# A change to a kernel

A Trainium2 kernel in raw Bass. Each change is traced through the code before it is run; then its result is given, and at the end why.

## The inputs

From the reference program:

~~~python
kernel_name = 'mk_flamingo_gated_d1_seqx_r8_ee8fb1'
~~~

The reference program's inputs, by name, type and shape:

~~~text
x: float32 [16, 128, 256]
ctx_1024: float32 [16, 128, 128]
g_xattn: float32 [1]
g_ffn: float32 [1]
L0_xattn_Wq: float32 [256, 256]
L0_xattn_bq: float32 [256]
L0_xattn_Wk: float32 [128, 256]
L0_xattn_bk: float32 [256]
L0_xattn_Wv: float32 [128, 256]
L0_xattn_bv: float32 [256]
L0_xattn_Wkv_dca: float32 [128, 512]
L0_xattn_bkv_dca: float32 [512]
L0_xattn_qn_w: float32 [16]
L0_xattn_qn_b: float32 [16]
L0_xattn_kn_w: float32 [16]
L0_xattn_kn_b: float32 [16]
L0_xattn_kn_dca_w: float32 [16]
L0_xattn_kn_dca_b: float32 [16]
L0_xattn_Wo: float32 [256, 256]
L0_xattn_bo: float32 [256]
L0_ffn_positions: int32 [2, 128]
L0_ffn_ln1_w: float32 [256]
L0_ffn_ln2_w: float32 [256]
L0_ffn_q_w: float32 [3072, 256]
L0_ffn_kv_w: float32 [4160, 256]
L0_ffn_o_w: float32 [256, 2048]
L0_ffn_gate_w: float32 [16, 256]
L0_ffn_w1: float32 [16, 352, 256]
L0_ffn_w2: float32 [16, 256, 176]
L0_ffn_sh_gu_w: float32 [704, 256]
L0_ffn_sh_down_w: float32 [256, 352]
~~~

## The kernel

This version passes the check below. Parts that the changes do not touch are left out, as marked.

~~~python
from contextlib import ExitStack
import numpy as np
import concourse.bass as bass
from concourse import mybir
from concourse.alu_op_type import AluOpType as ALU
ACT = mybir.ActivationFunctionType
AX = mybir.AxisListType
F32, F16, BF16 = mybir.dt.float32, mybir.dt.float16, mybir.dt.bfloat16
U32, I32 = mybir.dt.uint32, mybir.dt.int32
P = 128
NB, S, D = 16, 128, 256
KC = D // P
# ... lines 13 to 15 left out
XH, XD = 16, 16
DCA = 16
MAIN = S - DCA
NH, QHD, HD = 16, 192, 128
# ... lines 20 to 27 left out
WS = 64.0
PS = 256.0
WA = 2048
NQ = 4
QH = XH // NQ
PERIODS = GB + 1
SLOTS = NC // PERIODS
# ... lines 35 to 42 stand in the diff
    assert WALL % UNITS == 0
    with ExitStack() as ctx:
        def sb(name, shape, dt):
            return ctx.enter_context(nc.sbuf_tensor(name, shape, dt))
        sems = {}
        def sem(name):
            if name not in sems:
                sems[name] = ctx.enter_context(nc.semaphore(name))
            return sems[name]
# ... lines 52 to 59 stand in the diff
        def prime(eng, name):
            for s, by in primed.items():
                if by == name:
                    eng.sem_inc(sem(s), PRIMED)
        def seen(name, n):
            assert name in primed
            return sem(name), n + PRIMED
        whi = sb("whi", [P, WALL], F16)
        wlo = sb("wlo", [P, WALL], F16)
# ... lines 69 to 75 stand in the diff
        y_t = sb("y_t", [P, S], F32)
        x1 = sb("x1", [P, GB, D], F32)
        ysp = sb("ysp", [P, 4, S], F16)
        wT = sb("wT", [P, T], F16)
        sm = sb("sm", [P, 256], F32)
# ... lines 81 to 88 stand in the diff
            return ar[:, a:a + n].bitcast(F16)
        def bank16(b, n=1):
# ... lines 91 to 96 stand in the diff
        me_t, me_p = words(3072, 512), words(3584, 512)
        me_hl = halves(4096, 512).rearrange("p (l t) -> p l t", l=2)
        stage = [words(1024, UW), words(1024 + UW, UW)]
        stage_a = words(1024, WA)
        assert 1024 + max(2 * UW, WA) <= 4608
        A0 = 4608
# ... lines 103 to 105 left out
        phl = halves(A0 + 3584, 512).rearrange("p (l j k) -> p l j k", l=2, j=GB)
        pT = halves(A0 + 4096, 512).rearrange("p (l j k) -> p l j k", l=2, j=GB)
        oT = halves(A0 + 4608, 512).rearrange("p (l j k) -> p l j k", l=2, j=GB)
        wcat = halves(A0 + 2048, 256).rearrange("p (j c) -> p j c", j=GB)
# ... lines 110 to 115 left out
        sq = words(A0, 512).rearrange("p (h d) -> p h d", d=XD)
        cat = halves(A0, 1024).rearrange("p (h a b d) -> p h a b d", a=2, b=2, d=XD)
        catf = halves(A0, 1024)
# ... lines 119 to 133 stand in the diff
        rve4, rrs4 = sm[:, 44:48], sm[:, 48:52]
        mx4, nm4, es4, er4, eq4 = (sm[:, 52 + 4 * n:56 + 4 * n] for n in range(5))
        a_st, a_mv, a_ve, a_rs = sm[:, 72:78], sm[:, 78:80], sm[:, 80:81], sm[:, 81:82]
# ... lines 137 to 144 stand in the diff
        rt_8 = rt[:, 384:416].rearrange("p (j k) -> p j k", j=GB)
        rt_ix = rt[:, 416:448].bitcast(U32).rearrange("p (j k) -> p j k", j=GB)
        rt_xf = rt[:, 448:464].rearrange("p (j k) -> p j k", j=GB)
        rt_mx, rt_s, rt_r, rt_s2, rt_r2 = (rt[:, 464 + 4 * n:468 + 4 * n] for n in range(5))
        rt_eq = rt[:, 512:768].rearrange("p (j e k) -> p j e k", j=GB, e=NE)
# ... lines 150 to 157 stand in the diff
        def wcol(w, off, n=P):
            return w[:, bass.ds(off, n)]
        x_d = x.rearrange("b s d -> s b d")
        y_d = yT.rearrange("b k s -> k b s")
        out_d = out.rearrange("b s d -> s b d")
# ... lines 163 to 198 stand in the diff
                do(e, "cut", *c)
            if b3:
                third(e, s, *b3, None, False)
# ... lines 202 to 224 left out
        def last_experts(eng, e):
# ... lines 226 to 234 left out
            with eng.Fori(2, NC) as c:
                chunk(c)
# ... lines 237 to 251 stand in the diff
            sp.dma_start(msk[:, :], maskb).then_inc(sem("const_in"), 16)
            sp.dma_start(sl[:, :], sel).then_inc(sem("const_in"), 16)
            for u in range(UNITS):
                sp.wait_ge(sem("stage_cut"), max(u, 1))
                sp.dma_start(stage[u % 2], wall[:, u * UW:(u + 1) * UW]).then_inc(
                    sem(f"stage_in{u % 2}"), 16)
                if u % UPP == UPP - 1 and u // UPP + 1 < GB:
                    b = u // UPP + 1
                    sp.wait_ge(*seen("xa_yl", b))
                    sp.dma_start(y_t[:, :], y_d[:, b, :]).then_inc(sem("y_in"), 16)
            with sp.Fori(0, NG - 1) as g:
                sp.wait_ge(sem("z"), g + 1)
                sp.dma_start(x1[:, :, :], x_d[:, bass.ds((g + 1) * GB, GB), :]).then_inc(sem("x_in"), 16)
# ... lines 265 to 270 left out
            sp.wait_ge(sem("fin"), NG)
            sp.dma_start(out_d[:, (NG - 1) * GB:NG * GB, :], hid).then_inc(sem("out_done"), 16)
            sp.wait_ge(*seen("out_done", 16 * NG))
        @block.tensor
        def _(pe):
            prime(pe, "pe")
            mm = nc.tensor.matmul
            def three(o, l_hi, l_lo, r_hi, r_lo, start, stop):
                mm(o, l_hi, r_hi, start=start, stop=False, skip_group_check=True)
                mm(o, l_hi, r_lo, start=False, stop=False, skip_group_check=True)
                return mm(o, l_lo, r_hi, start=False, stop=stop, skip_group_check=True)
            def turn_rows(b, rows):
# ... lines 283 to 289 stand in the diff
                pe.wait_ge(*seen("xa_ck", i))
                turn_rows(XF, xs).then_inc(sem("xa_xTp"), 1)
# ... lines 292 to 298 left out
            def x1_query(i, j):
# ... lines 300 to 305 left out
            def x1_cat(i, j):
                pe.wait_ge(sem("xa_lo"), i + 1)
                for w, made in enumerate(("xa_catq", "xa_catp")):
                    if w == 1:
# ... lines 310 to 316 stand in the diff
                if q == 0:
                    pe.wait_ge(sem("xa_cq"), i + 1)
# ... lines 319 to 352 stand in the diff
                turn_rows(XP, xc).then_inc(sem("xa_cTp"), 1)
            def x3_project(i, j):
                pe.wait_ge(sem("xa_cT"), i + 1)
                for k in range(KC):
                    w = slice(1536 + k * D, 1536 + (k + 1) * D)
# ... lines 358 to 368 stand in the diff
                pe.wait_ge(*seen(free, n))
                for k in range(KC):
# ... lines 371 to 376 left out
            def up(g, c):
                gate_or_up(g, c, 1, UBK, "me_b", "u_ps")
                pe.wait_ge(*seen("me_v", g * NC + c))
                mm(bank(WBK), wcol(sl, c * P), wT[:, :], start=True, stop=True,
                   skip_group_check=True).then_inc(sem("w_ps"), 1)
            def down(g, c):
# ... lines 383 to 386 left out
                for j in range(GB):
                    o = bank(AB + j // 2)[:, (j % 2) * D:(j % 2 + 1) * D]
                    cc = slice(j * S, (j + 1) * S)
                    last = three(o, me_hl[:, 0, cc], me_hl[:, 1, cc], wcol(whi, off, D),
# ... lines 391 to 398 stand in the diff
                for l in range(2):
                    o = bank16(VB + l).rearrange("p (k j t) -> p k j t", k=KC, j=GB)
# ... lines 401 to 407 stand in the diff
                    off = wh + (w * D + k * P)
                    last = three(bank(QB + w), wcol(whi, off), wcol(wlo, off),
# ... lines 410 to 422 left out
            def scores(it):
# ... lines 424 to 426 left out
                mm(bank(SB_).rearrange("p (j k) -> p j k", j=GB), idb[:, :],
                   msk[:, :].unsqueeze(1).broadcast_to([P, GB, S]), start=True, stop=False,
                   skip_group_check=True)
# ... lines 430 to 434 left out
            def turn_p(it):
                pe.wait_ge(*seen("p_lo", it + 1))
                pe.wait_ge(*seen("pT_sb", it))
# ... lines 438 to 444 stand in the diff
                pe.wait_ge(*seen("o_lo", it))
# ... lines 446 to 457 left out
            def head(g, h, hm, first=False, second=False, last2=0):
# ... lines 459 to 469 left out
                    pe.wait_ge(sem("v_lo"), it + 2)
# ... lines 471 to 478 left out
                pe.wait_ge(sem("v_lo"), g * NH + 1)
# ... lines 480 to 490 left out
            def router(g):
                turn_x(g + 1)
                pe.wait_ge(sem("rms_xT"), g + 1)
                for j in range(GB):
                    for k in range(KC):
# ... lines 496 to 498 left out
                        last = mm(bank(OB)[:, j * NE:(j + 1) * NE], xl, grw[:, 1, k, :], start=False,
                                  stop=k == KC - 1, skip_group_check=True)
# ... lines 501 to 507 stand in the diff
            pe.wait_ge(sem("stage_cut"), 1)
# ... lines 509 to 518 left out
        def _(act):
            prime(act, "act")
            A = nc.scalar.activation
            def x1_norm(i, j):
                act.wait_ge(sem("xa_xn"), i + 1)
                A(xs[:, 0, :], xn, ACT.Copy).then_inc(sem("xa_xh"), 1)
            def x1_turn(i, j):
                act.wait_ge(sem("xa_xTp"), i + 1)
                A(xsT.rearrange("p l k t -> p (l k t)"), bank16(XF)[:, 0:512], ACT.Copy).then_inc(
                    sem("xa_xT"), 1)
            def x1_square(i, j):
                act.wait_ge(sem("xa_qk"), i + 1)
                A(sq, qk, ACT.Square).then_inc(sem("xa_sq"), 1)
            def x1_hi(i, j):
                act.wait_ge(sem("xa_n"), i + 1)
                A(cat[:, 0:16, 0, :, :], qk[:, 0:16, :].unsqueeze(2).broadcast_to([P, 16, 2, XD]), ACT.Copy)
                A(cat[:, 16:32, :, 0, :], qk[:, 16:32, :].unsqueeze(2).broadcast_to([P, 16, 2, XD]),
# ... lines 536 to 569 stand in the diff
                A(xcT.rearrange("p l k t -> p (l k t)"), bank16(XP)[:, 0:512], ACT.Copy).then_inc(
                    sem("xa_cT"), 1)
            def x3_h0(i, j):
                act.wait_ge(sem("xb_z"), i + 1)
                A(zjunk, z, ACT.Square, accum_out=b_ss).then_inc(sem("xb_ss"), 1)
# ... lines 575 to 581 stand in the diff
                    sem("xb_xT"), 1)
            def gate(g, c):
# ... lines 584 to 586 left out
                A(me_t, bank(GBK), ACT.Tanh, scale=0.5 / WS).then_inc(sem("me_t"), 1)
            def cut(g, c):
# ... lines 589 to 591 left out
                A(me_hl[:, 0, :], me_p, ACT.Copy).then_inc(sem("me_hi"), 1)
            def units(us):
                for u in us:
                    act.wait_ge(sem(f"stage_in{u % 2}"), 16 * (u // 2 + 1))
# ... lines 596 to 603 stand in the diff
                A(qkT[:, w, 0, :], bank(QB + w), ACT.Copy, scale=1.0 / WS).then_inc(
                    sem(("q_hi", "k_hi")[w]), 1)
            def hi_v(cnt, par, half):
                act.wait_ge(sem("v_ps"), cnt)
                A(vv[:, par, 0, 2 * half:2 * half + 2, :].rearrange("p j c -> p (j c)"), bank(VB),
                  ACT.Copy, scale=1.0 / WS).then_inc(sem("v_hi"), 1)
            def hi_o(it):
                act.wait_ge(*seen("o_ps", it + 1))
                act.wait_ge(*seen("op_ps", it))
                A(oT[:, 0].rearrange("p j k -> p (j k)"), bank(OB), ACT.Copy,
                  scale=1.0 / PS).then_inc(sem("o_hi"), 1)
            def head(g, h, hm, first=False, last2=0):
# ... lines 616 to 618 left out
                for j in range(GB):
                    last = A(pr[:, j, :], bank(SB_)[:, j * S:(j + 1) * S], ACT.Exp,
                             bias=nm4[:, j:j + 1], scale=QHD ** -0.5, accum_out=es4[:, j:j + 1])
# ... lines 622 to 654 left out
            act.wait_ge(sem("const_in"), 80)
            A(gt[:, 0:2], cs[:, C_GATE:C_GATE + 2], ACT.Tanh).then_inc(sem("gates"), 1)
            A(grw[:, 0].rearrange("p k e -> p (k e)"), cs[:, C_RT:C_RT + KC * NE], ACT.Copy,
              scale=WS).then_inc(sem("gr_hi"), 1)
# ... lines 659 to 671 left out
        def _(pool):
            prime(pool, "pool")
            TT = nc.gpsimd.tensor_tensor
            def rsqrt(out, tmp, in_, scale, eps, w, name, count):
                nc.gpsimd.tensor_scalar(tmp, in_, scale, eps, ALU.mult, ALU.add).then_inc(
                    sem(name + "_ve"), 1)
                pool.wait_ge(sem(name + "_ve"), count)
                TT(out, tmp, mhalf[:, 0:w], ALU.pow).then_inc(sem(name + "_rs"), 1)
            def x1_stats(i, j):
# ... lines 681 to 686 stand in the diff
                nc.gpsimd.tensor_copy(ysp[:, 0, 0:MAIN], y_t[:, 0:MAIN])
                nc.gpsimd.tensor_copy(ysp[:, 2, MAIN:S], y_t[:, MAIN:S]).then_inc(sem("xa_yh"), 1)
                pool.wait_ge(sem("xa_yh"), i + 1)
                TT(ysp[:, 1, 0:MAIN], y_t[:, 0:MAIN], ysp[:, 0, 0:MAIN], ALU.subtract)
                TT(ysp[:, 3, MAIN:S], y_t[:, MAIN:S], ysp[:, 2, MAIN:S],
                   ALU.subtract).then_inc(sem("xa_yl"), 1)
            def x1_turn(i, j):
                pool.wait_ge(sem("xa_xh"), i + 1)
                TT(xs[:, 1, :], xn, xs[:, 0, :], ALU.subtract).then_inc(sem("xa_xl"), 1)
            def x1_scale(i, j):
                v = qk.rearrange("p (w h) d -> p w h d", w=2)
                pool.wait_ge(sem("xa_n1"), i + 1)
                TT(v, v, ln_rows(C_LNW), ALU.mult).then_inc(sem("xa_n2"), 1)
                pool.wait_ge(sem("xa_n2"), i + 1)
                TT(v, v, ln_rows(C_LNB), ALU.add).then_inc(sem("xa_n"), 1)
            def x1_hi(i, j):
                pool.wait_ge(sem("xa_hi"), i + 1)
                TT(cat[:, 0:16, 1, :, :], qk[:, 0:16, :].unsqueeze(2).broadcast_to([P, 16, 2, XD]),
# ... lines 705 to 722 stand in the diff
                rsqrt(rs4[:, j:j + 1], b_ve, mv4[:, j, 1:2], 1.0, 1e-5, 1, "xb", i + 1)
# ... lines 724 to 727 left out
            def x3_split(i, j):
                pool.wait_ge(sem("xb_zh"), i + 1)
                TT(zs[:, 1, :], z, zs[:, 0, :], ALU.subtract).then_inc(sem("xb_zl"), 1)
            def cut(g, c):
# ... lines 732 to 738 stand in the diff
                    it = g * NH + h
                    pool.wait_ge(sem("p_r"), it + 1)
                    TT(pr, pr, eq4.unsqueeze(2).broadcast_to([P, GB, S]), ALU.mult).then_inc(
                        sem("p_n"), 1)
                    pool.wait_ge(sem("p_hi"), it + 1)
                    TT(phl[:, 1], pr, phl[:, 0], ALU.subtract).then_inc(sem("p_lo"), 1)
            def router(g):
# ... lines 746 to 748 left out
                nc.gpsimd.memset(wcat, 0.0).then_inc(sem("zeroed"), 1)
                pool.wait_ge(sem("zeroed"), g + 1)
                apart(pool)
# ... lines 752 to 760 stand in the diff
                attention(g)
# ... lines 762 to 767 left out
        def _(dve):
            prime(dve, "dve")
            V = nc.vector
            STT, TT = V.scalar_tensor_tensor, V.tensor_tensor
            qkf = qk.rearrange("p h d -> p (h d)")
            def x1_stats(i, j):
# ... lines 774 to 779 left out
            def x1_norm(i, j):
                dve.wait_ge(sem("xa_rs"), i + 1)
                dve.wait_ge(*seen("xa_catp", i))
                V.tensor_scalar(xn, x1[:, j, :], a_mv[:, 0:1], a_rs, ALU.subtract, ALU.mult).then_inc(
                    sem("xa_xn"), 1)
            def x1_query(i, j):
                dve.wait_ge(*seen("xa_kvp", i + 1))
                dve.wait_ge(*seen("xa_vl", i))
                STT(vf, bank(XF)[:, 256:512], 1.0 / WS, cs[:, 512:768], ALU.mult, ALU.add).then_inc(
                    sem("xa_v"), 1)
                STT(qkf[:, 256:512], bank(XF)[:, 0:256], 1.0 / WS, cs[:, 256:512], ALU.mult,
                    ALU.add).then_inc(sem("xa_k"), 1)
            def x1_square(i, j):
# ... lines 793 to 846 stand in the diff
                STT(z, bank(XP)[:, 0:D], 1.0 / WS, cs[:, C_BO:C_BO + D], ALU.mult, ALU.add).then_inc(
                    sem("xa_o"), 1)
                dve.wait_ge(*seen("xa_o", i + 1))
                STT(x1[:, j, :], z, gt[:, 0:1], x1[:, j, :], ALU.mult, ALU.add).then_inc(sem("xa_x1"), 1)
            def x3_stats(i, j):
                dve.wait_ge(sem("xa_x1"), i + 1)
                V.bn_stats(st4[:, j, :], x1[:, j, :]).then_inc(sem("xb_st"), 1)
                dve.wait_ge(sem("xb_st"), i + 1)
                apart(dve)
                V.bn_aggr(mv4[:, j, :], st4[:, j, :]).then_inc(sem("xb_mv"), 1)
            def x3_h0(i, j):
# ... lines 858 to 866 left out
            def up(g, c):
# ... lines 868 to 874 left out
                TT(me_p, me_t, bank(WBK), ALU.mult).then_inc(sem("me_v"), 1)
            hf = hid.rearrange("p j d -> p (j d)")
            def finish(g):
                dve.wait_ge(*seen("d_ps", g * NC + NC))
                dve.wait_ge(sem("z"), g + 1)
                STT(hf, bank(AB, 2), gt[:, 2:3], hf, ALU.mult, ALU.add).then_inc(sem("fin"), 1)
            def units(us):
                for u in us:
                    dve.wait_ge(sem("stage_hi"), u + 1)
                    c = slice(u * UW, (u + 1) * UW)
# ... lines 885 to 891 stand in the diff
                dve.wait_ge(sem(("q_hi", "k_hi")[w]), it + 1)
                STT(qkT[:, w, 1, :], bank(QB + w), 1.0 / WS, qkT[:, w, 0, :], ALU.mult,
                    ALU.subtract).then_inc(sem(("q_lo", "k_lo")[w]), 1)
            def lo_v(cnt, par, half):
                dve.wait_ge(sem("v_hi"), cnt)
                js = slice(2 * half, 2 * half + 2)
                STT(vv[:, par, 1, js, :].rearrange("p j c -> p (j c)"), bank(VB), 1.0 / WS,
                    vv[:, par, 0, js, :].rearrange("p j c -> p (j c)"), ALU.mult,
                    ALU.subtract).then_inc(sem("v_lo"), 1)
# ... lines 901 to 909 left out
            def head(g, h, hm, first=False, last2=0):
# ... lines 911 to 949 left out
            def router(g):
# ... lines 951 to 964 left out
                step = [0]
                def link(ins):
                    step[0] += 1
                    ins.then_inc(sem("rt_step"), 1)
                    dve.wait_ge(sem("rt_step"), g * RC + step[0])
                    apart(dve)
# ... lines 971 to 1001 left out
            dve.wait_ge(sem("const_in"), 80)
# ... lines 1003 to 1031 left out
def kernel(x, ctx_1024, g_xattn, g_ffn, L0_xattn_Wq, L0_xattn_bq, L0_xattn_Wk, L0_xattn_bk,
# ... lines 1033 to 1073 left out
    c[:, C_LN2:C_LN2 + D] = f(L0_ffn_ln2_w)
    c[:, C_GATE] = f(g_xattn)[0]
# ... lines 1076 to 1090 stand in the diff
    args = [nc.dram_tensor(n, a.shape, mybir.dt.from_np(a.dtype), kind="ExternalInput").ap()
            for n, a in arrays.items()]
# ... lines 1093 to 1096 left out
~~~

## The check

Each version is built for the chip and then run in the instruction-level simulator with its race detector on. The run must end, and the outputs must be finite and agree with the reference within bounds. A version can fail by a data race, a semaphore race, a deadlock, NaN or inf, wrong values, a read of memory that it has not written, or a refusal by the build. The simulator fills memory that was never written with NaN and refuses most reads of bytes that still belong to an earlier tile.

## Change 1, to the kernel above

~~~diff
--- before.py
+++ after.py
@@ -35,8 +35,8 @@
 UPP = UNITS // GB
 NEWTON = 13
 SEGS = ((0, slice(0, MAIN)), (1, slice(MAIN, S)))
-C_BIAS, C_LNW, C_LNB, C_BO, C_LN1, C_LN2, C_GATE, C_RT, C_IOTA, CWID = (
-    0, 768, 800, 832, 1088, 1344, 1600, 1602, 1634, 1650)
+C_BIAS, C_LNW, C_LNB, C_BO, C_LN1, C_LN2, C_GATE, C_RT, C_IOTA, C_SEG, CWID = (
+    0, 768, 800, 832, 1088, 1344, 1600, 1602, 1634, 1650, 1652)
 PRIMED = 1
 MASKED = -1.0e12
 def build(nc, x, yT, wa, wall, cst, ident, identb, maskb, sel, out):
@@ -52,8 +52,8 @@
         primed = {"p_exp": "act", "pT_sb": "dve", "o_lo": "dve", "me_a": "dve", "me_b": "dve",
                   "me_v": "dve", "p_lo": "pool", "pT_ps": "pe", "op_ps": "pe", "me_lo": "pool",
                   "o_ps": "pe", "d_ps": "pe", "out_done": "sp", "xa_yl": "pool", "xa_kvp": "pe",
-                  "xa_catp": "pe", "xa_ck": "act", "xa_s": "pe", "xa_vl": "pool", "xa_pv": "pe",
-                  "xa_sub": "dve", "xa_pl": "pool", "xa_pTp": "pe", "xa_cl": "dve", "xa_o": "dve",
+                  "xa_catp": "pe", "xa_ck": "act", "xa_sT": "pe", "xa_vl": "dve", "xa_pv": "pe",
+                  "xa_e": "act", "xa_pl": "pool", "xa_mTp": "pe", "xa_cl": "dve", "xa_o": "dve",
                   "xa_cTp": "pe", "xb_tp": "pe", "xb_xT": "act"}
         def apart(eng):
             eng.sem_inc(sem("apart"), 1)
@@ -69,7 +69,7 @@
         wahi = sb("wahi", [P, WA], F16)
         walo = sb("walo", [P, WA], F16)
         cs = sb("cs", [P, CWID], F32)
-        idn = sb("idn", [P, P], F16)
+        idn2 = sb("idn2", [P, 2 * P], F16)
         idb = sb("idb", [P, P], BF16)
         msk = sb("msk", [P, S], BF16)
         sl = sb("sl", [P, NC * P], F16)
@@ -81,8 +81,9 @@
         gt = sb("gt", [P, 3], F32)
         mhalf = sb("mhalf", [P, GB], F32)
         grw = sb("grw", [P, 2, KC, NE], F16)
-        ar = sb("ar", [P, 9984], F32)
+        ar = sb("ar", [P, 10016], F32)
         ps = ctx.enter_context(nc.psum_tensor("ps", [P, 8, 512], F32))
+        idn, seg = idn2[:, 0:P], idn2[:, P:2 * P]
         def words(a, n):
             return ar[:, a:a + n]
         def halves(a, n):
@@ -91,6 +92,9 @@
             return ps[:, b:b + n, :].rearrange("p b w -> p (b w)").bitcast(F16)
         def bank(b, n=1):
             return ps[:, b:b + n, :].rearrange("p b w -> p (b w)")
+        XS, XP, XF = 0, 1, 2
+        SB_, QB, KB, VB, TB, OB, AB = 0, 1, 2, 3, 4, 5, 6
+        GBK, UBK, WBK = 3, 4, 5
         xTn = halves(0, 1024).rearrange("p (l k t) -> p l k t", l=2, k=KC)
         xT = halves(1024, 1024).rearrange("p (l k t) -> p l k t", l=2, k=KC)
         hid = words(2048, 1024).rearrange("p (j d) -> p j d", j=GB)
@@ -119,15 +123,15 @@
         qk = words(A0 + 1024, 512).rearrange("p (h d) -> p h d", d=XD)
         vf = words(A0 + 1536, 256)
         catT = halves(A0 + 1792, 1024).rearrange("p (w h t) -> p w h t", w=2, h=8)
-        vs = halves(A0 + 2816, 256).rearrange("p (l d) -> p l d", l=2)
-        xp = words(A0 + 3072, 512).rearrange("p (h k) -> p h k", h=QH)
-        xphl = halves(A0 + 3584, 512).rearrange("p (l h k) -> p l h k", l=2, h=QH)
-        xpT = halves(A0 + 4096, 512).rearrange("p (l h k) -> p l h k", l=2, h=QH)
-        xc = halves(A0 + 4608, 256).rearrange("p (l d) -> p l d", l=2)
-        xcT = halves(A0 + 4864, 256).rearrange("p (l k t) -> p l k t", l=2, k=KC)
-        zs = halves(A0 + 4864, 256).rearrange("p (l d) -> p l d", l=2)
-        zjunk = words(A0 + 4864, 256)
-        z = words(A0 + 5120, 256)
+        vs = halves(A0 + 2816, 544).rearrange("p (l h s c) -> p l h s c", l=2, h=XH, s=2)
+        xp = words(A0 + 3360, 512)
+        xpT = halves(A0 + 3872, 512).rearrange("p (l h q) -> p l h q", l=2, h=QH)
+        shift = halves(A0 + 4384, 256)
+        xc = halves(A0 + 4640, 256).rearrange("p (l d) -> p l d", l=2)
+        xcT = halves(A0 + 4896, 256).rearrange("p (l k t) -> p l k t", l=2, k=KC)
+        zs = halves(A0 + 4896, 256).rearrange("p (l d) -> p l d", l=2)
+        zjunk = words(A0 + 4896, 256)
+        z = words(A0 + 5152, 256)
         st4 = sm[:, 0:24].rearrange("p (j s) -> p j s", j=GB)
         mv4 = sm[:, 24:32].rearrange("p (j s) -> p j s", j=GB)
         ve4, rs4, ss4 = sm[:, 32:36], sm[:, 36:40], sm[:, 40:44]
@@ -137,8 +141,10 @@
         b_st, b_mv, b_ve, b_rs = sm[:, 82:88], sm[:, 88:90], sm[:, 90:91], sm[:, 91:92]
         b_ss, b_ve2, b_rs2 = sm[:, 92:93], sm[:, 93:94], sm[:, 94:95]
         a_ss, a_v, a_y, a_t = (sm[:, 96 + 32 * n:128 + 32 * n] for n in range(4))
-        a_mx, a_sm, a_r, a_r2 = (sm[:, 224 + 8 * n:232 + 8 * n].rearrange("p (s h) -> p s h", s=2)
-                                 for n in range(4))
+        a_mx, a_r = (sm[:, 224 + 8 * n:232 + 8 * n].rearrange("p (h s) -> p h s", s=2)
+                     for n in range(2))
+        a_mn = sm[:, 240:244].bitcast(F16).rearrange("p (h s) -> p h s", s=2)
+        ln_ps = sm[:, 244:245]
         rt = words(3072, 768)
         rt_l, rt_e, rt_p, rt_m, rt_w, rt_f = (
             rt[:, 64 * n:64 * n + 64].rearrange("p (j e) -> p j e", j=GB) for n in range(6))
@@ -150,8 +156,10 @@
         def context(l, q):
             return xc[:, l, :].rearrange("p (r b d) -> p r b d", b=2, d=XD)[
                 :, 4 * (q // 2):4 * (q // 2) + 4, q % 2, :]
-        def context_ps():
-            return bank(XP)[:, 0:QH * XD].rearrange("p (h d) -> p h d", d=XD)
+        def head_of(q, h):
+            return 2 * (4 * (q // 2) + h) + q % 2
+        ctx_ps = bank(XP)[:, 0:QH * 2 * (XD + 1)].rearrange("p (h s c) -> p h s c", h=QH, s=2)
+        ctx_sum = bank(XP)[:, 256:256 + QH * XD].rearrange("p (h d) -> p h d", d=XD)
         def ln_rows(c):
             return cs[:, c:c + 32].rearrange("p (w d) -> p w d", w=2).unsqueeze(2).broadcast_to(
                 [P, 2, XH, XD])
@@ -163,36 +171,41 @@
         def do(e, name, *args):
             if name in e:
                 e[name](*args)
-        def third(e, s, i, j, n_sub, alpha):
+        def third(e, s, i, j, n_e, alpha):
             if alpha:
                 name = ("x3_turn_c", "x3_x1", "x3_h0", "x3_split", "x3_turn")[s]
             else:
                 name = ("x3_project", "x3_stats", "x3_rms", None, None)[s]
             if name == "x3_turn":
-                do(e, name, i, j, n_sub)
+                do(e, name, i, j, n_e)
             elif name:
                 do(e, name, i, j)
         def slot(e, s, c, before, b1, b2, b3, extra):
+            def newton(part):
+                if b1 and s == 3:
+                    do(e, "x1_newton", *b1, part)
             if b2 and s < NQ:
                 do(e, "x2_scores", b2[0], s)
+            newton(0)
             if c is not None:
                 do(e, "gate", *c)
+            newton(1)
             if b2 and s == 0:
-                do(e, "x2_values", b2[0])
-            if b2 and s < NQ:
-                do(e, "x2_sums", b2[0], s)
+                do(e, "x2_values", *b2)
             if b3:
                 third(e, s, *b3, b2[0] * NQ + NQ if b2 else None, True)
             if b2 and s >= 1:
-                do(e, "x2_turn", b2[0], s - 1)
+                do(e, "x2_context", b2[0], s - 1)
+            newton(2)
             if b2 and s < NQ:
-                do(e, "x2_split", b2[0], s)
-            if b1:
-                do(e, ("x1_stats", "x1_turn", "x1_query", "x1_var", "x1_hi")[s], *b1)
+                do(e, "x2_maxima", b2[0], s)
+            newton(3)
+            if b1 and s != 3:
+                do(e, ("x1_stats", "x1_turn", "x1_query", None, "x1_hi")[s], *b1)
             if c is not None:
                 do(e, "up", *c)
-            if b2 and s >= 1:
-                do(e, "x2_context", b2[0], s - 1)
+            if b2 and s < NQ:
+                do(e, "x2_exp", b2[0], s)
             if before:
                 do(e, "down", *before)
             if c is not None:
@@ -237,15 +250,12 @@
             do(e, "down", g, NC - 1)
             do(e, "finish", g)
         block = ctx.enter_context(nc.Block())
-        XS, XP, XF = 0, 1, 2
-        SB_, QB, KB, VB, TB, OB, AB = 0, 1, 2, 3, 4, 5, 6
-        GBK, UBK, WBK = 3, 4, 5
         @block.sync
         def _(sp):
             prime(sp, "sp")
             sp.dma_start(stage_a, wa).then_inc(sem("wa_in"), 16)
             sp.dma_start(cs[:, :], cst).then_inc(sem("const_in"), 16)
-            sp.dma_start(idn[:, :], ident).then_inc(sem("const_in"), 16)
+            sp.dma_start(idn2[:, :], ident).then_inc(sem("const_in"), 16)
             sp.dma_start(x1[:, :, :], x_d[:, 0:GB, :]).then_inc(sem("x_in"), 16)
             sp.dma_start(y_t[:, :], y_d[:, 0, :]).then_inc(sem("y_in"), 16)
             sp.dma_start(idb[:, :], identb).then_inc(sem("const_in"), 16)
@@ -283,7 +293,7 @@
                 t = bank16(b)[:, 0:512].rearrange("p (l k t) -> p l k t", l=2, k=KC)
                 for l in range(2):
                     for k in range(KC):
-                        last = nc.tensor.transpose(t[:, l, k, :], rows[:, l, k * P:(k + 1) * P], idn[:, :])
+                        last = nc.tensor.transpose(t[:, l, k, :], rows[:, l, k * P:(k + 1) * P], idn)
                 return last
             def x1_turn(i, j):
                 pe.wait_ge(sem("xa_xl"), i + 1)
@@ -310,7 +320,7 @@
                         pe.wait_ge(sem("xa_cq"), i + 1)
                     for n in range(8):
                         last = nc.tensor.transpose(bank16(XF)[:, n * P:(n + 1) * P],
-                                                   catf[:, (8 * w + n) * P:(8 * w + n + 1) * P], idn[:, :])
+                                                   catf[:, (8 * w + n) * P:(8 * w + n + 1) * P], idn)
                     last.then_inc(sem(made), 1)
             def x2_scores(i, q):
                 n = i * NQ + q
@@ -319,34 +329,39 @@
                     pe.wait_ge(*seen("xa_ck", i + 1))
                     if not (isinstance(i, int) and i == 0):
                         pe.wait_ge(*seen("xb_xT", i - 1))
-                pe.wait_ge(*seen("xa_sub", n))
+                pe.wait_ge(*seen("xa_e", n))
                 r = slice(64 * (q % 2), 64 * (q % 2) + 64)
                 for h in range(QH):
                     pair = 4 * (q // 2) + h
                     last = mm(bank(XS)[:, h * P:(h + 1) * P], catT[r, 0, pair, :], catT[r, 1, pair, :],
                               start=True, stop=True, skip_group_check=True)
                 last.then_inc(sem("xa_s"), 1)
-            def x2_turn(i, q):
+            def x2_maxima(i, q):
+                pe.wait_ge(sem("xa_mn"), i * NQ + q + 1)
+                for h in range(QH):
+                    last = nc.tensor.transpose(bank16(XS)[0:2, h * P:(h + 1) * P], a_mn[:, h, :], idn)
+                last.then_inc(sem("xa_mTp"), 1)
+            def x2_exp(i, q):
+                pe.wait_ge(sem("xa_mT"), i * NQ + q + 1)
+                mm(bank(XS), seg, shift, start=True, stop=False, skip_group_check=True)
+                r = slice(64 * (q % 2), 64 * (q % 2) + 64)
+                for h in range(QH):
+                    pair = 4 * (q // 2) + h
+                    last = mm(bank(XS)[:, h * P:(h + 1) * P], catT[r, 1, pair, :], catT[r, 0, pair, :],
+                              start=False, stop=h == QH - 1, skip_group_check=True)
+                last.then_inc(sem("xa_sT"), 1)
+            def x2_context(i, q):
                 n = i * NQ + q
                 pe.wait_ge(*seen("xa_pl", n + 1))
-                pe.wait_ge(*seen("xa_cl", n))
-                if q == 0:
-                    pe.wait_ge(*seen("xa_o", i))
-                for l in range(2):
-                    for h in range(QH):
-                        last = nc.tensor.transpose(bank16(XP)[:, (l * QH + h) * P:(l * QH + h + 1) * P],
-                                                   xphl[:, l, h, :], idn[:, :])
-                last.then_inc(sem("xa_pTp"), 1)
-            def x2_context(i, q):
-                n = i * NQ + q
                 if q == 0:
                     pe.wait_ge(*seen("xa_vl", i + 1))
-                pe.wait_ge(sem("xa_pT"), n + 1)
+                    pe.wait_ge(sem("xa_ones"), i + 1)
+                    pe.wait_ge(*seen("xa_o", i))
+                pe.wait_ge(*seen("xa_cl", n))
                 for h in range(QH):
-                    head = 2 * (4 * (q // 2) + h) + q % 2
-                    c = slice(head * XD, (head + 1) * XD)
-                    last = three(bank(XP)[:, h * XD:(h + 1) * XD], xpT[:, 0, h, :], xpT[:, 1, h, :],
-                                 vs[:, 0, c], vs[:, 1, c], True, True)
+                    v_hi, v_lo = (vs[:, l, head_of(q, h)].rearrange("p s c -> p (s c)") for l in range(2))
+                    last = three(ctx_ps[:, h].rearrange("p s c -> p (s c)"), xpT[:, 0, h, :],
+                                 xpT[:, 1, h, :], v_hi, v_lo, True, True)
                 last.then_inc(sem("xa_pv"), 1)
             def x3_turn_c(i, j):
                 pe.wait_ge(*seen("xa_cl", i * NQ + NQ))
@@ -358,11 +373,11 @@
                     last = three(bank(XP)[:, 0:D], xcT[:, 0, k, :], xcT[:, 1, k, :],
                                  wahi[:, w], walo[:, w], k == 0, k == KC - 1)
                 last.then_inc(sem("xa_yp"), 1)
-            def x3_turn(i, j, n_sub):
+            def x3_turn(i, j, n_e):
                 pe.wait_ge(sem("xb_zl"), i + 1)
                 pe.wait_ge(*seen("xb_xT", i))
-                if n_sub is not None:
-                    pe.wait_ge(*seen("xa_sub", n_sub))
+                if n_e is not None:
+                    pe.wait_ge(*seen("xa_e", n_e))
                 turn_rows(XS, zs).then_inc(sem("xb_tp"), 1)
             def gate_or_up(g, c, w, b, free, made):
                 n = g * NC + c
@@ -391,8 +406,8 @@
                                  wcol(wlo, off, D), first and j % 2 == 0, end and j % 2 == 1)
                 last.then_inc(sem("d_ps"), 1)
             steps = dict(x1_turn=x1_turn, x1_keys=x1_keys, x1_query=x1_query, x1_cat=x1_cat,
-                         x2_scores=x2_scores, x2_turn=x2_turn, x2_context=x2_context,
-                         x3_turn_c=x3_turn_c, x3_project=x3_project, x3_turn=x3_turn,
+                         x2_scores=x2_scores, x2_maxima=x2_maxima, x2_exp=x2_exp,
+                         x2_context=x2_context, x3_turn_c=x3_turn_c, x3_project=x3_project, x3_turn=x3_turn,
                          gate=gate, up=up, down=down)
             def turn_x(n):
                 pe.wait_ge(sem("rms_lo"), n)
@@ -401,7 +416,7 @@
                     for k in range(KC):
                         for j in range(GB):
                             last = nc.tensor.transpose(o[:, k, j, :], xrs[:, l, j, k * P:(k + 1) * P],
-                                                       idn[:, :])
+                                                       idn)
                 last.then_inc(sem("rms_tp"), 1)
             def project(w, wh):
                 for k in range(KC):
@@ -438,7 +453,7 @@
                 o = bank16(TB).rearrange("p (l j k) -> p l j k", l=2, j=GB)
                 for l in range(2):
                     for j in range(GB):
-                        last = nc.tensor.transpose(o[:, l, j, :], phl[:, l, j, :], idn[:, :])
+                        last = nc.tensor.transpose(o[:, l, j, :], phl[:, l, j, :], idn)
                 last.then_inc(sem("pT_ps"), 1)
             def attend(it, par, odd):
                 pe.wait_ge(*seen("pT_sb", it + 1))
@@ -501,7 +516,7 @@
                 last.then_inc(sem("rt_ps"), 1)
                 pe.wait_ge(sem("rt_cat"), g + 1)
                 for j in range(GB):
-                    last = nc.tensor.transpose(bank16(OB)[:, j * P:(j + 1) * P], wcat[:, j, :], idn[:, :])
+                    last = nc.tensor.transpose(bank16(OB)[:, j * P:(j + 1) * P], wcat[:, j, :], idn)
                 last.then_inc(sem("wT_ps"), 1)
                 pe.wait_ge(sem("wT_sb"), g + 1)
             pe.wait_ge(sem("const_in"), 80)
@@ -536,34 +551,36 @@
                   ACT.Copy).then_inc(sem("xa_hi"), 1)
             def x1_cat(i, j):
                 act.wait_ge(sem("xa_catq"), i + 1)
-                act.wait_ge(*seen("xa_s", i * NQ))
+                act.wait_ge(*seen("xa_sT", i * NQ))
                 A(catT[:, 0].rearrange("p h t -> p (h t)"), bank16(XF), ACT.Copy).then_inc(
                     sem("xa_cq"), 1)
                 act.wait_ge(*seen("xa_catp", i + 1))
                 A(catT[:, 1].rearrange("p h t -> p (h t)"), bank16(XF), ACT.Copy).then_inc(
                     sem("xa_ck"), 1)
-            def x2_values(i):
+            def x2_values(i, j):
                 act.wait_ge(sem("xa_v"), i + 1)
                 act.wait_ge(*seen("xa_pv", i * NQ))
-                A(vs[:, 0, :], vf, ACT.Copy).then_inc(sem("xa_vh"), 1)
-            def x2_scores(i, q):
-                act.wait_ge(*seen("xa_sub", i * NQ + q + 1))
-                A(xp, xp, ACT.Exp, scale=XD ** -0.5).then_inc(sem("xa_e"), 1)
-            def x2_split(i, q):
+                for s in range(2):
+                    last = A(vs[:, 0, :, s, 0:XD], vf.rearrange("p (h d) -> p h d", d=XD), ACT.Copy,
+                             scale=cs[:, C_SEG + s:C_SEG + s + 1])
+                last.then_inc(sem("xa_vh"), 1)
+            def x2_maxima(i, q):
+                act.wait_ge(*seen("xa_mTp", i * NQ + q + 1))
+                act.wait_ge(*seen("xa_sT", i * NQ + q))
+                A(shift[0:2, :], bank16(XS)[0:2, 0:512], ACT.Copy).then_inc(sem("xa_mT"), 1)
+            def x2_exp(i, q):
                 n = i * NQ + q
-                act.wait_ge(sem("xa_pn"), n + 1)
-                act.wait_ge(*seen("xa_pTp", n))
-                A(xphl[:, 0], xp, ACT.Copy).then_inc(sem("xa_ph"), 1)
-            def x2_turn(i, q):
-                n = i * NQ + q
-                act.wait_ge(*seen("xa_pTp", n + 1))
+                act.wait_ge(*seen("xa_sT", n + 1))
+                act.wait_ge(*seen("xa_pl", n))
+                A(xp, bank(XS), ACT.Exp, bias=ln_ps, scale=XD ** -0.5).then_inc(sem("xa_e"), 1)
+                act.wait_ge(*seen("xa_e", n + 1))
                 act.wait_ge(*seen("xa_pv", n))
-                A(xpT.rearrange("p l h k -> p (l h k)"), bank16(XP), ACT.Copy).then_inc(sem("xa_pT"), 1)
+                A(xpT[:, 0].rearrange("p h q -> p (h q)"), xp, ACT.Copy).then_inc(sem("xa_ph"), 1)
             def x2_context(i, q):
-                act.wait_ge(*seen("xa_pv", i * NQ + q + 1))
+                act.wait_ge(sem("xa_c"), i * NQ + q + 1)
                 if q == 0:
                     act.wait_ge(*seen("xa_cTp", i))
-                A(context(0, q), context_ps(), ACT.Copy, scale=1.0 / PS).then_inc(sem("xa_ch"), 1)
+                A(context(0, q), ctx_sum, ACT.Copy).then_inc(sem("xa_ch"), 1)
             def x3_turn_c(i, j):
                 act.wait_ge(*seen("xa_cTp", i + 1))
                 act.wait_ge(*seen("xb_tp", i))
@@ -575,7 +592,7 @@
             def x3_split(i, j):
                 act.wait_ge(sem("xb_zr"), i + 1)
                 A(zs[:, 0, :], z, ACT.Copy).then_inc(sem("xb_zh"), 1)
-            def x3_turn(i, j, n_sub):
+            def x3_turn(i, j, n_e):
                 act.wait_ge(*seen("xb_tp", i + 1))
                 A(xTn[:, :, :, j * S:(j + 1) * S],
                   bank16(XS)[:, 0:512].rearrange("p (l k t) -> p l k t", l=2, k=KC), ACT.Copy).then_inc(
@@ -596,8 +613,8 @@
                     A(whi[:, u * UW:(u + 1) * UW], stage[u % 2], ACT.Copy, scale=WS).then_inc(
                         sem("stage_hi"), 1)
             steps = dict(x1_norm=x1_norm, x1_turn=x1_turn, x1_square=x1_square, x1_hi=x1_hi,
-                         x1_cat=x1_cat, x2_values=x2_values, x2_scores=x2_scores, x2_split=x2_split,
-                         x2_turn=x2_turn, x2_context=x2_context, x3_turn_c=x3_turn_c, x3_h0=x3_h0,
+                         x1_cat=x1_cat, x2_values=x2_values, x2_maxima=x2_maxima, x2_exp=x2_exp,
+                         x2_context=x2_context, x3_turn_c=x3_turn_c, x3_h0=x3_h0,
                          x3_split=x3_split, x3_turn=x3_turn, gate=gate, cut=cut, units=units)
             def hi_q(w, it):
                 act.wait_ge(sem(("q_ps", "k_ps")[w]), it + 1)
@@ -681,6 +698,8 @@
                 pool.wait_ge(sem("xa_mv"), i + 1)
                 apart(pool)
                 rsqrt(a_rs, a_ve, a_mv[:, 1:2], 1.0, 1e-5, 1, "xa", i + 1)
+                if j == 0:
+                    nc.gpsimd.memset(shift, 0.0)
                 pool.wait_ge(sem("y_in"), i * 16 + 16)
                 pool.wait_ge(*seen("xa_kvp", i))
                 apart(pool)
@@ -705,18 +724,18 @@
                    cat[:, 0:16, 0, :, :], ALU.subtract)
                 TT(cat[:, 16:32, :, 1, :], qk[:, 16:32, :].unsqueeze(2).broadcast_to([P, 16, 2, XD]),
                    cat[:, 16:32, :, 0, :], ALU.subtract).then_inc(sem("xa_lo"), 1)
-            def x2_values(i):
-                pool.wait_ge(sem("xa_vh"), i + 1)
-                TT(vs[:, 1, :], vf, vs[:, 0, :], ALU.subtract).then_inc(sem("xa_vl"), 1)
-            def x2_sums(i, q):
-                pool.wait_ge(sem("xa_r2"), i * NQ + q + 1)
-                for s, k in SEGS:
-                    last = TT(xp[:, :, k], xp[:, :, k],
-                              a_r2[:, s, :].unsqueeze(2).broadcast_to([P, QH, k.stop - k.start]), ALU.mult)
-                last.then_inc(sem("xa_pn"), 1)
-            def x2_split(i, q):
+            def x2_values(i, j):
+                pool.wait_ge(*seen("xa_pv", i * NQ))
+                apart(pool)
+                for s in range(2):
+                    nc.gpsimd.tensor_copy(vs[:, 0, :, s, XD:XD + 1],
+                                          cs[:, C_SEG + s:C_SEG + s + 1].unsqueeze(1)
+                                          .broadcast_to([P, XH, 1]))
+                nc.gpsimd.memset(vs[:, 1, :, :, XD:XD + 1], 0.0).then_inc(sem("xa_ones"), 1)
+            def x2_exp(i, q):
                 pool.wait_ge(sem("xa_ph"), i * NQ + q + 1)
-                TT(xphl[:, 1], xp, xphl[:, 0], ALU.subtract).then_inc(sem("xa_pl"), 1)
+                TT(xpT[:, 1].rearrange("p h q -> p (h q)"), xp, xpT[:, 0].rearrange("p h q -> p (h q)"),
+                   ALU.subtract).then_inc(sem("xa_pl"), 1)
             def x3_stats(i, j):
                 pool.wait_ge(sem("xb_mv"), i + 1)
                 apart(pool)
@@ -732,7 +751,7 @@
                 pool.wait_ge(sem("me_hi"), g * NC + c + 1)
                 TT(me_hl[:, 1, :], me_p, me_hl[:, 0, :], ALU.subtract).then_inc(sem("me_lo"), 1)
             steps = dict(x1_stats=x1_stats, x1_turn=x1_turn, x1_scale=x1_scale, x1_hi=x1_hi,
-                         x2_values=x2_values, x2_sums=x2_sums, x2_split=x2_split, x3_stats=x3_stats,
+                         x2_values=x2_values, x2_exp=x2_exp, x3_stats=x3_stats,
                          x3_rms=x3_rms, x3_split=x3_split, cut=cut)
             def attention(g):
                 with pool.Fori(0, NH) as h:
@@ -752,9 +771,10 @@
                 nc.gpsimd.memset(wcat[:, :, NE:NE + 1], 1.0).then_inc(sem("one_set"), 1)
                 pool.wait_ge(sem("rms_hi"), g + 1)
                 TT(xrs[:, 1], xr, xrs[:, 0], ALU.subtract).then_inc(sem("rms_lo"), 1)
+            nc.gpsimd.memset(ln_ps, float(np.log(PS))).then_inc(sem("half_set"), 1)
             nc.gpsimd.memset(mhalf[:, :], -0.5).then_inc(sem("half_set"), 1)
             nc.gpsimd.memset(ysp[:, :, :], 0.0).then_inc(sem("half_set"), 1)
-            pool.wait_ge(sem("half_set"), 2)
+            pool.wait_ge(sem("half_set"), 3)
             pool.wait_ge(sem("const_in"), 80)
             cross(steps, 0, False)
             with pool.Fori(0, NG - 1) as g:
@@ -793,54 +813,58 @@
                 dve.wait_ge(sem("xa_qp"), i + 1)
                 STT(qkf[:, 0:256], bank(XF)[:, 0:256], 1.0 / WS, cs[:, 0:256], ALU.mult,
                     ALU.add).then_inc(sem("xa_qk"), 1)
-            def x1_var(i, j):
-                dve.wait_ge(sem("xa_sq"), i + 1)
-                V.tensor_reduce(a_ss, sq, AX.X, ALU.add).then_inc(sem("xa_nt"), 1)
-                step = [1]
-                def link(make):
-                    dve.wait_ge(sem("xa_nt"), i * NEWTON + step[0])
+            def x1_newton(i, j, part):
+                yi, vi = a_y.bitcast(I32), a_v.bitcast(I32)
+                start = [
+                    lambda: V.tensor_reduce(a_ss, sq, AX.X, ALU.add),
+                    lambda: V.tensor_scalar(a_v, a_ss, 1.0 / XD, 1e-6, ALU.mult, ALU.add),
+                    lambda: V.tensor_scalar(yi, vi, 1, None, ALU.arith_shift_right),
+                    lambda: V.tensor_scalar(yi, yi, -1, 0x5f3759df, ALU.mult, ALU.add)]
+                turn = [
+                    lambda: TT(a_t, a_y, a_y, ALU.mult),
+                    lambda: STT(a_t, a_t, -0.5, a_v, ALU.mult, ALU.mult),
+                    lambda: STT(a_y, a_t, 1.5, a_y, ALU.add, ALU.mult)]
+                at = 0 if part == 0 else len(start) + (part - 1) * len(turn)
+                for make in (turn if part else start):
+                    if at == 0:
+                        dve.wait_ge(sem("xa_sq"), i + 1)
+                    else:
+                        dve.wait_ge(sem("xa_nt"), i * NEWTON + at)
                     make().then_inc(sem("xa_nt"), 1)
-                    step[0] += 1
-                yi, vi = a_y.bitcast(I32), a_v.bitcast(I32)
-                link(lambda: V.tensor_scalar(a_v, a_ss, 1.0 / XD, 1e-6, ALU.mult, ALU.add))
-                link(lambda: V.tensor_scalar(yi, vi, 1, None, ALU.arith_shift_right))
-                link(lambda: V.tensor_scalar(yi, yi, -1, 0x5f3759df, ALU.mult, ALU.add))
-                for n in range(3):
-                    link(lambda: TT(a_t, a_y, a_y, ALU.mult))
-                    link(lambda: STT(a_t, a_t, -0.5, a_v, ALU.mult, ALU.mult))
-                    link(lambda: STT(a_y, a_t, 1.5, a_y, ALU.add, ALU.mult))
-                assert step[0] == NEWTON
+                    at += 1
             def x1_scale(i, j):
                 dve.wait_ge(sem("xa_nt"), i * NEWTON + NEWTON)
                 TT(qk, qk, a_y.unsqueeze(2).broadcast_to([P, 32, XD]), ALU.mult).then_inc(sem("xa_n1"), 1)
             def x2_scores(i, q):
                 n = i * NQ + q
                 sc = bank(XS).rearrange("p (h k) -> p h k", h=QH)
-                dve.wait_ge(*seen("xa_s", n + 1))
+                dve.wait_ge(sem("xa_s"), n + 1)
                 for s, k in SEGS:
-                    last = V.tensor_reduce(a_mx[:, s, :], sc[:, :, k], AX.X, ALU.max)
+                    last = V.tensor_reduce(a_mx[:, :, s], sc[:, :, k], AX.X, ALU.max)
                 last.then_inc(sem("xa_mx"), 1)
                 dve.wait_ge(sem("xa_mx"), n + 1)
-                dve.wait_ge(*seen("xa_pl", n))
-                for s, k in SEGS:
-                    last = TT(xp[:, :, k], sc[:, :, k],
-                              a_mx[:, s, :].unsqueeze(2).broadcast_to([P, QH, k.stop - k.start]),
-                              ALU.subtract)
-                last.then_inc(sem("xa_sub"), 1)
-            def x2_sums(i, q):
+                dve.wait_ge(*seen("xa_mTp", n))
+                V.tensor_scalar(a_mn, a_mx, -1.0, None, ALU.mult).then_inc(sem("xa_mn"), 1)
+            def x2_values(i, j):
+                dve.wait_ge(sem("xa_vh"), i + 1)
+                for s in range(2):
+                    last = STT(vs[:, 1, :, s, 0:XD], vf.rearrange("p (h d) -> p h d", d=XD),
+                               cs[:, C_SEG + s:C_SEG + s + 1], vs[:, 0, :, s, 0:XD], ALU.mult,
+                               ALU.subtract)
+                last.then_inc(sem("xa_vl"), 1)
+            def x2_context(i, q):
                 n = i * NQ + q
-                dve.wait_ge(sem("xa_e"), n + 1)
-                for s, k in SEGS:
-                    last = V.tensor_reduce(a_sm[:, s, :], xp[:, :, k], AX.X, ALU.add)
-                last.then_inc(sem("xa_sm"), 1)
-                dve.wait_ge(sem("xa_sm"), n + 1)
-                V.reciprocal(a_r, a_sm).then_inc(sem("xa_r"), 1)
+                dve.wait_ge(*seen("xa_pv", n + 1))
+                V.reciprocal(a_r, ctx_ps[:, :, :, XD]).then_inc(sem("xa_r"), 1)
                 dve.wait_ge(sem("xa_r"), n + 1)
-                V.tensor_scalar(a_r2, a_r, PS, None, ALU.mult).then_inc(sem("xa_r2"), 1)
-            def x2_context(i, q):
-                dve.wait_ge(sem("xa_ch"), i * NQ + q + 1)
-                STT(context(1, q), context_ps(), 1.0 / PS, context(0, q), ALU.mult,
-                    ALU.subtract).then_inc(sem("xa_cl"), 1)
+                TT(ctx_ps[:, :, :, 0:XD], ctx_ps[:, :, :, 0:XD],
+                   a_r.unsqueeze(3).broadcast_to([P, QH, 2, XD]), ALU.mult).then_inc(sem("xa_t"), 1)
+                dve.wait_ge(sem("xa_t"), n + 1)
+                V.tensor_reduce(ctx_sum, ctx_ps[:, :, :, 0:XD].rearrange("p h s c -> p h c s"), AX.X,
+                                ALU.add).then_inc(sem("xa_c"), 1)
+                dve.wait_ge(sem("xa_ch"), n + 1)
+                TT(context(1, q), ctx_sum, context(0, q), ALU.subtract).then_inc(
+                    sem("xa_cl"), 1)
             def x3_x1(i, j):
                 dve.wait_ge(sem("xa_yp"), i + 1)
                 dve.wait_ge(*seen("xb_tp", i))
@@ -885,7 +909,7 @@
                     STT(wlo[:, c], stage[u % 2], WS, whi[:, c], ALU.mult, ALU.subtract).then_inc(
                         sem("stage_cut"), 1)
             steps = dict(x1_stats=x1_stats, x1_norm=x1_norm, x1_query=x1_query, x1_square=x1_square,
-                         x1_var=x1_var, x1_scale=x1_scale, x2_scores=x2_scores, x2_sums=x2_sums,
+                         x1_newton=x1_newton, x1_scale=x1_scale, x2_scores=x2_scores, x2_values=x2_values,
                          x2_context=x2_context, x3_x1=x3_x1, x3_stats=x3_stats, x3_h0=x3_h0,
                          x3_rms=x3_rms, gate=gate, up=up, finish=finish, units=units)
             def lo_q(w, it):
@@ -1076,15 +1100,21 @@
     c[:, C_GATE + 1] = f(g_ffn)[0]
     c[:, C_RT:C_RT + KC * NE] = f(L0_ffn_gate_w).reshape(NE, KC, P).transpose(2, 1, 0).reshape(P, KC * NE)
     c[:, C_IOTA:C_IOTA + NE] = np.arange(NE)
+    c[:MAIN, C_SEG] = 1
+    c[MAIN:, C_SEG + 1] = 1
     sel = np.zeros((P, NC * P), np.float16)
     rows = np.arange(NC * P)
     sel[np.minimum(rows // EI, NE), rows] = 0.5 / WS / WS
     sel[32 + np.minimum(rows // EI, NE), rows] = 0.5 / WS / WS
     mask = np.where(np.tril(np.ones((S, S), bool)), 0.0, MASKED)
+    ident = np.zeros((P, 2 * P), np.float16)
+    ident[:, :P] = np.eye(P)
+    ident[0, P:P + MAIN] = 1
+    ident[1, P + MAIN:] = 1
     arrays = {
         "in_x": f(x), "in_yT": np.ascontiguousarray(f(ctx_1024).transpose(0, 2, 1)),
         "in_wa": np.ascontiguousarray(wa), "in_wall": wall, "in_cst": c,
-        "in_ident": np.eye(P, dtype=np.float16), "in_identb": np.eye(P).astype(ml_dtypes.bfloat16),
+        "in_ident": ident, "in_identb": np.eye(P).astype(ml_dtypes.bfloat16),
         "in_maskb": mask.astype(ml_dtypes.bfloat16), "in_sel": sel,
     }
     nc = bacc.Bacc("TRN2", target_bir_lowering=False, num_devices=1)
~~~

### Trace

1. The hunks in order.
- Constants: `C_SEG` at 1650 and `CWID` 1652.
- `primed`: `xa_s`, `xa_sub` and `xa_pTp` go. `xa_sT` (pe), `xa_e` (act) and `xa_mTp` (pe) come in. `xa_vl` moves to dve.
- `idn` becomes `idn2` [P, 256] with views `idn` and `seg`. `ar` grows to 10016 words.
- Bank names are defined earlier. Arena: new `vs`, `xp`, `xpT` and `shift`; `xc` to `z` move up 32 words.
- `sm`: `a_mx`, `a_r`, `a_mn` (f16) and `ln_ps`. PSUM views `ctx_ps` and `ctx_sum` lie in bank XP.
- Schedule: `x1_var` becomes four `x1_newton` parts at s=3. `x2_maxima` and `x2_exp` replace sums, turn and split.
- PE: transposed scores in XS, and a context matmul with 34 columns per head.
- ACT, Pool, DVE: matching producers and consumers. The host fills `C_SEG` and `ident`.

2. Arena sizes. `halves(A0 + 2816, 544)` gives 1088 halves, and 2·16·2·17 = 1088. That ends at 3360. `xp` ends at 3872, `xpT` (1024 halves = 2·4·128) at 4384, `shift` (512 halves) at 4640, `xc` at 4896, `xcT`/`zs` at 5152 and `z` at 5408. 4608 + 5408 = 10016, the new size. In `sm`, `a_mx` takes 224–231, `a_r` 232–239, `a_mn` 240–243 (8 halves) and `ln_ps` 244. Nothing overlaps. SBUF growth is 128 + 256 + 8 bytes.

3. Newton counts. Part 0 runs at = 0..3, part 1 4..6, part 2 7..9 and part 3 10..12, so there are 13 increments and `NEWTON = 13`. At=0 waits `xa_sq` at i+1; the others wait `i * NEWTON + at`, as the old chain did. Part 0 now sits earlier in slot 3. Could `xa_sq` come later than that? The line that places `x1_square` is left out, but its producer waits only `xa_qk`, which DVE makes from the query work of slot 2.

4. Does `shift` hold NaN or attention data when `mm(bank(XS), seg, shift, ...)` reads all 128 rows? ACT writes rows 0 and 1 only. Pool runs `memset(shift, 0.0)` at j == 0, after `xa_mv`. The words overlap `pT` (A0+4096..4608), so the memset must follow attention's last `attend`. SP loads the next `x1` only after `sp.wait_ge(sem("z"), g + 1)`, and the new statistics come from that load. DVE's x1_stats and z lines are left out, but z is the value after attention. Rows 2..127 stay zero for j = 1..3, since experts use words below A0. The memset carries no increment. The later Pool instruction with `xa_yh` completes after each core's earlier share, and the keys reach PE through `xa_yl`, ahead of ACT's first shift write.

5. XS bank over one n. PE writes scores after `seen("xa_e", n)`, and DVE reads them after `xa_s` n+1. DVE writes `a_mn` after `xa_mx` and `seen("xa_mTp", n)`. PE transposes [128,2] to [2,128] in f16 after `xa_mn`. ACT copies after `xa_mTp`, and PE rewrites XS after `xa_mT`. ACT reads it after `xa_sT` and increments `xa_e`. Each handover waits for the last reader, so no two engines hold XS. At s=4 `x3_turn` waits `xa_e` at b2·4+4, the fourth exp. The next batch's q=0 still waits `xb_xT`. `shift` is rewritten only after `seen("xa_sT", n)`.

6. PSUM bits. The seg matmul has `start=True` over all 512 columns and sets their bits, as the Trainium skill's PSUM page describes. The four 64-row matmuls with `start=False` then add to 128 columns each. Nothing clears the bits between them.

7. Meaning of the transposed product. With `catT[r, 1]` stationary and `catT[r, 0]` moving, keys lie on partitions and queries on columns. `seg[0, m]` is 1 for m < 112 and `seg[1, m]` for the rest, so key m gets −max of its own segment. The f16 rounding of the maximum is common to the numerator and the ones column, so it cancels. Exp gives 256·exp(0.25·(s−mx)), near 256 at most, which fits f16.

8. `ln_ps`: Pool writes it first and waits `half_set` at 3 before cross, which matches three increments. ACT's first use is far downstream of Pool's signals. Other waits on `half_set` in omitted lines cannot be seen.

9. `vs`. Columns 0..15 hi come from ACT after `xa_v` and `seen("xa_pv", i * NQ)`. Lo comes from DVE after `xa_vh`. Column 16 comes from Pool, hi the indicator and lo 0.0. All 1088 halves have a writer, and PE at q=0 waits both `xa_vl` and `xa_ones`. Is Pool's wait stale for the first batch of a later group? `xa_pv` at 16 was met before attention, but Pool already passed that batch's `xa_mv` in the previous period, so the load of the new group orders it. `vf` is overwritten only after `seen("xa_vl", i)`, whose DVE writer already waited for ACT's read.

10. XP bank. PE context waits `seen("xa_cl", n)` and, at q=0, `xa_o`. Its outputs are 4·34 = 136 columns, clear of `ctx_sum` at 256..319. DVE takes the reciprocal of [P,4,2] after `xa_pv`, scales in place after `xa_r` and reduces after `xa_t`. ACT copies after `xa_c`, and DVE subtracts after `xa_ch`. Each DVE instruction has one PSUM input (`a_r` and context are SBUF), and its PSUM writes are fp32. The sums are positive, since each segment holds its own maximum. The factor 256 cancels, so dropping `1.0 / PS` is right.

11. `xp` and `xpT`. Exp waits `seen("xa_pl", n)`, so Pool has finished its read of the previous `xp`. The f16 copy waits `xa_e` n+1 and `seen("xa_pv", n)`. Pool's lo part follows `xa_ph`. `catT` is rewritten only after `seen("xa_sT", i * NQ)`, which covers both uses.

12. Is there a cycle? In slot s, PE runs scores(s), context(s−1), maxima(s), up and exp(s). Context needs Pool's exp(s−1) from the slot before. Exp needs ACT maxima(s), which follows ACT context(s−1), which needs DVE's `xa_c`, which needs PE context(s−1), already ahead in PE's order. Pool's `x2_exp` now follows `x1_stats`, whose inputs are DVE statistics and a y load freed by an earlier `xa_yl`. First trip n=0: the primed values satisfy `xa_e`, `xa_mTp`, `xa_pl`, `xa_pv` and `xa_cl`. At q=3 context runs at s=4. No loop closes.

13. Operands. Scale as a [P,1] fp32 pointer on ACT is allowed, as the Trainium skill's ScalarE page says. Pool touches SBUF only. Transposes keep f16. `seen` is called only with primed names in the printed lines.

14. Weighing. No fault was found. The riskiest access is PE's full read of `shift`, closed by the Pool memset at j == 0 behind `xa_mv`. Next is the reuse of XS, closed by `xa_mT` and `xa_e`. Remaining doubt lies in the left-out arena views and the unseen step placement. The forecast is a pass.

Verdict before the run: it passes the check (chance of passing: 82 in 100).

### Result

The version passed the check.

## Why change 1 passed

A near version deadlocked:

~~~text
DeadlockException: Deadlock detected!
simulate(): machine quiescent with 10 timeline(s) still parked — deadlock:
  Core 0: DVE waits for PE, PE waits for DVE.
  The program has branches, so an instruction said to be still to come may never run.
  Core 0: DVE is stuck at I-6736 (Reciprocal, kernel.py:858): xa_pv (Sem118) is 5 and must be >= 6. PE I-461 (Matmult, kernel.py:291) would add 1, but comes 12 instructions after I-449, where PE is stuck; 27 more instructions would add to it.
[cut]
~~~

From that version to this one:

~~~diff
--- before.py
+++ after.py
@@ -193,4 +193,6 @@
             if b2 and s == 0:
                 do(e, "x2_values", *b2)
+            if b3:
+                third(e, s, *b3, b2[0] * NQ + NQ if b2 else None, True)
             if b2 and s >= 1:
                 do(e, "x2_context", b2[0], s - 1)
@@ -198,6 +200,4 @@
             if b2 and s < NQ:
                 do(e, "x2_maxima", b2[0], s)
-            if b3:
-                third(e, s, *b3, b2[0] * NQ + NQ if b2 else None, True)
             newton(3)
             if b1 and s != 3:
~~~

`third` and `x2_context` share bank XP. At q = 0 PE's `x2_context` waits `seen("xa_o", i)` before its matmuls, and DVE adds to `xa_o` in `x3_x1`, the s = 1 entry of `third` for the previous batch. Change 1 moves `x2_context` up to directly behind `third`. Since `do(e, "x2_context", b2[0], s - 1)` still stands after `third(..., True)`, DVE issues `x3_x1` before it waits `seen("xa_pv", n + 1)`. `x3_x1` needs `xa_yp`, which `x3_project` made at the end of slot 0.

The near version ran `third` after `x2_maxima`. In slot 1 DVE then entered `x2_context` first and stopped at the reciprocal. The message has `xa_pv` at 5 and needing 6: with PRIMED = 1 that is n = 4, batch 1 and q = 0. Four heads of three matmuls are 12 instructions, matching I-461 standing 12 after I-449. PE's own semaphore is not named; likely it is `xa_o`, needing 2 (i = 1 plus PRIMED), while batch 0's increment waited behind the stuck DVE. Batch 0 escaped because priming met its wait. The deciding rule comes from the code: each engine's program order against the other's wait.

On a chip. No chip run of this version is shown, and a pass in the simulator leaves that open.

The trace in hindsight. The forecast was right. Step 12 took up the question of a cycle but decided it incompletely: it followed PE, ACT and Pool orders and the primed first trip, never DVE's `x3_x1` against `x2_context`, nor batch 1, where priming no longer meets `xa_o`. Step 10 quoted the `xa_o` wait without placing its producer. Step 4's "The words overlap `pT` (A0+4096..4608)" is short: `shift` is A0+4384 to 4640, so it also overlaps the first 32 words of `oT`, from A0+4608. Step 3 rested on the unseen placement of `x1_square`, step 8 on other unseen `half_set` waits, and step 4 partly on left-out z lines. The pass settles these three doubts for the simulator only.

To carry over. When a change reorders steps of different pipeline batches that share a PSUM bank, check on each engine that the step freeing the bank is issued before any wait whose producer needs it free, and do so for the first batch whose wait priming no longer meets, for `xa_o` here the second.
